# A change to a kernel

A Trainium2 kernel in raw Bass. Each change is traced through the code before it is run; then its result is given, and at the end why.

## The inputs

From the reference program:

~~~python
kernel_name = 'mk_vit_tower_cls_d1_tok_img512_r4_086c2f'
~~~

The reference program's inputs, by name, type and shape:

~~~text
x: float32 [64, 2, 104, 104]
cls_tok: float32 [1, 1, 128]
L0_tok_gamma: float32 [10, 104, 104]
L0_tok_beta: float32 [10, 104, 104]
L0_tok_W: float32 [128, 10, 8, 8]
L0_tok_b: float32 [128]
L0_attn_Wq: float32 [128, 128]
L0_attn_Wk: float32 [128, 128]
L0_attn_Wv: float32 [128, 128]
L0_attn_memory0: float32 [128, 128]
L0_ffn_W: float32 [7, 160, 160]
L0_ffn_b: float32 [7, 160]
~~~

## The kernel

This version passes the check below. Parts that the changes do not touch are left out, as marked.

~~~python
from contextlib import ExitStack
import concourse.bass as bass
from concourse import mybir
F32 = mybir.dt.float32
F32R = mybir.dt.float32r
ALU = mybir.AluOpType
ACT = mybir.ActivationFunctionType
AX = mybir.AxisListType
P = 128
B = 64
E = 128
S = 104
HALF = 4
N = S // (2 * HALF)
PATCHES = N * N
SHIFTS = 5
LR = 0.01
LN_EPS = 1e-5
TOK_EPS = 1e-7
PIXELS = 2 * SHIFTS * S * S
TILES = (PATCHES + 1) // 2
PER_GROUP = 4
GROUPS = (TILES + PER_GROUP - 1) // PER_GROUP
TOKENS = 2 * PER_GROUP
COLS = TOKENS * B
EARLY = 5
LEAD = 2
START = -LEAD * PER_GROUP
CONV_END = 71
ROW_SLOTS = 4
ROW = (N + N + 1) * B
RING = 2 * N
G_SLOTS = 10
VALUE_SLOTS = 8
STATE_SLOTS = 8
H_SLOTS = 5
H2_SLOTS = 6
OUT_SLOTS = 6
PRODUCTS = 3
TERM_ROWS = PRODUCTS * TOKENS * 2
STAT_CHUNKS = [(0, 16), (16, 16), (32, 20), (52, 16), (68, 16), (84, 12), (96, 8)]
STATS = [(0, 4, "mid", 3), (100, 4, "mid", 3), (0, 4, "edge", 2), (100, 4, "edge", 2),
         (4, 48, "edge", 3), (52, 44, "edge", 3), (96, 4, "edge", 3)] + [(4 * q, 4, "mid", 5) for q in range(1, 25)]
WQ, WK, WV, MEM, IDENT, SAME = range(6)
def tokens_of(g):
    return range(TOKENS * g, min(TOKENS * g + TOKENS, PATCHES))
def tiles_of(g):
    return range(PER_GROUP * g, min(PER_GROUP * g + PER_GROUP, TILES))
TOP, BOTTOM = 3, 1
LAST_ROW = N * (N - 1)
# ... lines 51 to 64 left out
def conv_items(g):
    return [(g, s, a, n) for s in range(SHIFTS) for a, n in pieces(g, s)]
LATE_ITEMS = [item for g in range(EARLY, GROUPS) for item in conv_items(g)]
LATE_COST = [n for _, _, _, n in LATE_ITEMS]
FIRST = (2, 2, 1, 1, 1, 1, 1, 1)
def late_item_step(i):
    if i < sum(FIRST):
        return START + next(k for k in range(len(FIRST)) if i < sum(FIRST[:k + 1]))
    return int(sum(LATE_COST[sum(FIRST):i]) / sum(LATE_COST[sum(FIRST):]) * CONV_END)
ITEM_STEPS = [late_item_step(i) for i in range(len(LATE_ITEMS))]
GROUP_STEP = {g: max(st for (gi, _, _, _), st in zip(LATE_ITEMS, ITEM_STEPS) if gi == g) for g in range(EARLY, GROUPS)}
def last_group_of_row(r):
    return (N * r + N - 1) // TOKENS
TAIL = PER_GROUP * (GROUPS - 4)
BACK = 4
def sum_step(t):
    return t - t % PER_GROUP + 1 + t % PER_GROUP // 2
def add_step(g):
    return PER_GROUP * g + 2 * PER_GROUP - 1
def affine_step(g):
    return add_step(g) + 1 + PER_GROUP
def finish_step(t):
    return affine_step(t // PER_GROUP) + 1 + t % PER_GROUP
LAST = GROUPS - 2
LAST_TILES = range(PER_GROUP * LAST, TILES)
EARLY_ROWS = 4
BY_SCALAR = ((2, 4), (3, 4), (4, 3))
BY_VECTOR = ((4, 4),)
ROW_4_TOKENS = {-7: (0, 5), -6: (5, 4), -4: (9, 4)}
EARLY_TOKENS = TOKENS * EARLY
CORNER = 3 * N
def pool_scales(r, s):
    return SHIFTS * (r - 1) + s + 1 - len([at for at in BY_SCALAR + BY_VECTOR if at <= (r, s)])
FIRST_SCALES = (-7, -5, -4, -3, -2)
def scale_step(r, s):
    if r == EARLY_ROWS:
        return FIRST_SCALES[s]
    g = last_group_of_row(r - 2)
    steps = [st for (gi, si, _, _), st in zip(LATE_ITEMS, ITEM_STEPS) if gi == g and si == s]
    return 1 + max(steps)
LATE_SCALES = [(r, s, scale_step(r, s)) for r in range(EARLY_ROWS, N) for s in range(SHIFTS)
               if (r, s) not in BY_SCALAR + BY_VECTOR + ((N - 1, BOTTOM + 1),)]
def tower(nc, x_rows, x_windows, first_offsets, first_gamma, gamma, beta, weight, top_weight, last_row, smalls, bias, owners, cls_tok,
          out, parked):
    with ExitStack() as ctx:
        def sb(name, shape, dtype=F32):
            return ctx.enter_context(nc.sbuf_tensor(name, shape, dtype))
        def pb(name):
            return ctx.enter_context(nc.psum_tensor(name, [P, 512], F32))
        def sem(name):
            return ctx.enter_context(nc.semaphore(name))
# ... lines 116 to 154 left out
        powers = sb("powers", [P, 12])
# ... lines 156 to 163 left out
        var = sb("var", [P, GROUPS + BACK, 2 * PER_GROUP + 1])
        rstd = sb("rstd", [P, GROUPS + BACK, 2 * PER_GROUP + 1])
# ... lines 166 to 173 left out
        h2 = [spare[:, (H_SLOTS + i) * width:(H_SLOTS + i + 1) * width] for i in range(H2_SLOTS)]
# ... lines 175 to 262 left out
        out_done = sem("out_done")
        h2_ready = sem("h2_ready")
        ln2_stats_ready = sem("ln2_stats_ready")
# ... lines 266 to 268 left out
        ln2_affine_ready = sem("ln2_affine_ready")
        result_ready = sem("result_ready")
        last_three_ready = sem("last_three_ready")
        pool_finished = sem("pool_finished")
        out_scaled = sem("out_scaled")
        pool_h2_ready = sem("pool_h2_ready")
        last_stored = sem("last_stored")
        def tile_no(t):
            return t + 2
        def states_to(t):
            return 1 + 2 * (t + 1)
        def gain_of(t):
            return ln2_gain[:, ln2_col(t):ln2_col(t) + 1]
        def shift_of(t):
            return ln2_shift[:, ln2_col(t):ln2_col(t) + 1]
        def out_bank(g):
            return {LAST - 1: turn_ps, LAST: conv_ps[0], LAST + 1: first_ps}.get(g, out_ps)
        def early_bank(g):
            return turn_ps if g == 0 else first_ps if g % 2 else second_ps
        def turn_bank(g):
            return turn_ps if g <= LAST else conv_ps[0]
        def vr_bank(t):
            if t in (1, 3):
                return second_ps
            if t in LAST_TILES[2:]:
                return second_ps if t % 2 else first_ps
            return conv_ps[1] if t >= TAIL + PER_GROUP and t % 2 == 0 else vr_ps
        def rho_of(t):
            return last_rstd[:, t - LAST_TILES[0]:t - LAST_TILES[0] + 1] if t in LAST_TILES else rstd[
                :, t // PER_GROUP, t % PER_GROUP:t % PER_GROUP + 1]
        def high_of(g):
            return last_high[:] if g > LAST else g_high[:, g % 2, 0:len(tiles_of(g)) * E]
        def low_of(g):
            return last_low[:] if g > LAST else g_low[:, g % 2, 0:len(tiles_of(g)) * E]
        def ln2_tiles(g):
            return LAST_TILES if g == LAST else tiles_of(g)
        def ln2_part(buf, g):
            return buf[:, g + BACK, PER_GROUP:PER_GROUP + len(ln2_tiles(g)) + (g == 0)]
        def banks_of(t):
            g = t // PER_GROUP
            if g == LAST - 1:
                return turn_ps, conv_ps[0]
            if g == LAST:
                return conv_ps[1], vr_ps
            return (second_ps, None) if g > LAST else (first_ps, second_ps)
        def ln2_col(t):
            return t if t < PER_GROUP else t + 1
        def ln2_cols(g):
            return ln2_col(ln2_tiles(g)[0]), ln2_col(ln2_tiles(g)[-1]) + (2 if g == 0 else 1)
        def last_cols(part):
            return (ln2_col(LAST_TILES[0]), ln2_col(LAST_TILES[3])) if part == 0 else (ln2_col(LAST_TILES[3]), ln2_col(TILES - 1) + 1)
        def last_part(buf, part):
            at = PER_GROUP + 3 * part
            return buf[:, LAST + BACK, at:at + 3 - part]
        def wait_scaled(eng, s, a, n):
            last = (a + n - 1) // N
            if a // N == 0:
                eng.wait_ge(scaled_first, s + 1)
            if a + n - 1 == CORNER:
                eng.wait_ge(corner_scaled, s + 1)
                last -= 1
            if (last, s) in BY_SCALAR:
                eng.wait_ge(scaled_by_scalar, BY_SCALAR.index((last, s)) + 1)
            elif (last, s) in BY_VECTOR:
                eng.wait_ge(scaled_by_vector, 1)
            elif last > 0:
                eng.wait_ge(scaled_rows, pool_scales(last, s))
        def wait_group(eng, g):
            if g < EARLY:
                eng.wait_ge(g_whole, g + 1)
            else:
                eng.wait_ge(g_ready, g + 1)
        def tile_of(buf, slots, t):
            at = (t % PER_GROUP) * E
            return buf[t // PER_GROUP % slots][:, at:at + E]
        def scale_shift(eng, r, s):
            offsets = (r if s < 3 else r - 1) % ROW_SLOTS
            right = N + (s - 1) % 2
            window = rows[:, r % ROW_SLOTS, 0:N] if s == 0 else rows[:, offsets, right:right + N]
            skip = 1 if r * N == CORNER else 0
            gains = gam_first[:, s] if r == 0 else gam[:, s, r * N + skip:r * N + N]
            if (r, s) == (N - 1, BOTTOM):
                gains = bottom[:, E:E + N]
            at = r % 2 * N
            return eng.tensor_tensor(scaled[:, s, at + skip:at + N], window[:, skip:N],
                                     gains.unsqueeze(2).to_broadcast([P, N - skip, B]), ALU.mult)
        block = ctx.enter_context(nc.Block())
        @block.sync
        def _(sp):
            def load_row(r):
                if r >= ROW_SLOTS:
                    sp.wait_ge(scaled_rows, pool_scales(r - 3, SHIFTS - 1))
                    sp.wait_ge(scaled_by_scalar, len([at for at in BY_SCALAR if at[0] <= r - 3]))
                    if r - 3 >= EARLY_ROWS:
                        sp.wait_ge(scaled_by_vector, 1)
                    if r - 3 >= CORNER // N:
                        sp.wait_ge(corner_scaled, SHIFTS)
                sp.dma_start(rows[:, r % ROW_SLOTS], x_windows[:, r]).then_inc(row_in[r % ROW_SLOTS], 16)
            def load_images(i):
                row, count = STAT_CHUNKS[i]
                sp.dma_start(images[:, row:row + count], x_rows[:, row:row + count]).then_inc(images_in[i], 16)
            def store(g):
                sp.wait_ge(result_ready, g + 1)
                if g in (LAST - 2, LAST - 1):
                    sp.wait_ge(pool_finished, g - LAST + 3)
                count = len(tiles_of(g))
                block_of = result[g % OUT_SLOTS].rearrange("p (k e) -> p k e", e=E)
                for half in range(2):
                    sp.dma_start(out[:, bass.ds(1 + TOKENS * g + half, count, 2)],
                                 block_of[half * B:half * B + B, 0:count]).then_inc(stored[g % OUT_SLOTS], 16)
            sp.dma_start(gam_first[:], first_gamma).then_inc(first_gamma_in, 16)
            sp.dma_start(rows[:, 0, 0:N], x_windows[:, 0, 0:N]).then_inc(row_in[0], 16)
            sp.dma_start(wt[:], weight).then_inc(weight_in, 16)
            sp.dma_start(rows[:, 0, N:2 * N + 1], x_windows[:, 0, N:2 * N + 1]).then_inc(first_right_in, 16)
# ... lines 383 to 411 left out
            for t in range(START, TAIL):
                if t == 0:
                    sp.dma_start(bottom[:], last_row).then_inc(bottom_in, 16)
                while next_row < N and (next_row - 3 < EARLY_ROWS or scale_step(next_row - 3, SHIFTS - 1) < t):
                    load_row(next_row)
                    next_row += 1
                for g in range(GROUPS):
                    if finish_step(PER_GROUP * g + PER_GROUP - 1) + 1 == t:
                        if g == 0:
                            sp.wait_ge(result_ready, 1)
                            sp.dma_start(out[:, 0], cls_result[B:P]).then_inc(cls_stored, 16)
                        store(g)
            for g in range(GROUPS):
                if finish_step(PER_GROUP * g + PER_GROUP - 1) + 1 >= TAIL and g < LAST:
                    store(g)
            sp.wait_ge(result_ready, LAST + 2)
            sp.wait_ge(last_three_ready, 1)
            at = (H_SLOTS + H2_SLOTS + LAST % OUT_SLOTS) * width
            sp.dma_start(out[:, bass.ds(1 + TOKENS * LAST, PER_GROUP + 1, 2)],
                         spare[0:B, at:at + (PER_GROUP + 1) * E].rearrange("p (k e) -> p k e", e=E)).then_inc(last_stored, 16)
            for i in range(OUT_SLOTS):
                sp.wait_ge(stored[i], 32 * len([g for g in range(LAST) if g % OUT_SLOTS == i]))
            sp.wait_ge(cls_stored, 16)
            sp.wait_ge(last_stored, 32)
        @block.tensor
        def _(pe):
            def conv(item):
                g, s, a, n = item
                if s == 0 and a == tokens_of(g)[0] and g >= 2:
                    pe.wait_ge(g_ready, g - 1)
                wait_scaled(pe, s, a, n)
                at, first = (a - tokens_of(g)[0]) * B, s == 0 and a == tokens_of(g)[0]
                held = wt[:, s]
                if s == TOP and a < N:
                    pe.wait_ge(top_in, 16)
                    held = top_wt[:]
# ... lines 448 to 459 left out
            def conv_shifts(g, a, z):
                for item in conv_items(g):
                    if a <= item[1] < z:
                        conv(item)
            def late_conv(t, half):
                share = [i for i, st in enumerate(ITEM_STEPS) if st == t]
                mid = (len(share) + 1) // 2
                for i in share[:mid] if half == 0 else share[mid:]:
                    conv(LATE_ITEMS[i])
            def early(g):
                if g > 2:
                    pe.wait_ge(g_whole, g - 1)
                pe.matmul(early_bank(g)[:, 0:COLS], terms[:, g], own_scales[:], start=True, stop=True).then_inc(early_terms, 1)
            def turn(g):
                wait_group(pe, g)
                if 0 < g <= LAST:
                    pe.wait_ge(h_ready, g)
                for i in range(len(tiles_of(g))):
                    last = pe.transpose(turn_bank(g)[:, i * E:i * E + E], g_t[:, g % G_SLOTS, i * E:i * E + E],
                                        small[:, IDENT])
                last.then_inc(turned, 1)
            def vr(t):
                g, at = t // PER_GROUP, (t % PER_GROUP) * E
                pe.wait_ge(low_ready, g + 1)
                if t == 1:
                    pe.wait_ge(g_whole, EARLY)
                if t in LAST_TILES[2:4]:
                    pe.wait_ge(state_ready, states_to(TAIL + 3))
                else:
                    pe.wait_ge(vr_ready, tile_no(t) - (2 if t >= TAIL + PER_GROUP or 0 < t < PER_GROUP else 1))
                for i, (x, w) in enumerate(((low_of(g), w_high), (high_of(g), w_low), (high_of(g), w_high))):
                    last = pe.matmul(vr_bank(t)[:, 0:2 * E], x[:, at:at + E], w[:], start=(i == 0), stop=(i == 2))
                last.then_inc(vr_done, 1)
            def products(g):
                tiles = tiles_of(g)
                pe.wait_ge(vr_ready, tile_no(tiles[-1]))
                for t in tiles:
                    at, slot = (t % PER_GROUP) * E, t % VALUE_SLOTS
# ... lines 498 to 500 left out
                    if t < TILES - 1:
                        second = pe.matmul(second_bank[:, at:at + E], values[B:P, slot, 0], values[B:P, slot, 1], start=True,
                                           stop=True, skip_group_check=True)
                first.then_inc(first_done, len(tiles))
                if tiles[-1] < TILES - 1:
                    second.then_inc(second_done, len(tiles))
            def reads(g):
                tiles = tiles_of(g)
                for t in tiles:
                    at = (t % PER_GROUP) * E
                    pe.wait_ge(state_ready, min(states_to(t), states_to(TILES - 1) - 1))
                    for half in range(2 if t < TILES - 1 else 1):
                        a = half * B
                        last = pe.matmul(out_bank(g)[a:a + B, at:at + E], g_t[:, g % G_SLOTS, at + a:at + a + B],
                                         state[:, t % STATE_SLOTS, half], start=True, stop=True, skip_group_check=True)
                last.then_inc(out_done, len(tiles))
            def step(t):
                g, i = t // PER_GROUP, t % PER_GROUP
                if t == START:
                    late_conv(t, 0)
                if i == 0 and g + LEAD < GROUPS:
                    turn(g + LEAD)
                if t > START:
                    late_conv(t, 0)
                if t + PER_GROUP >= 0:
                    vr(t + PER_GROUP)
                if t == TAIL - 1:
                    turn(LAST)
                if t in (START + 1, START + 2):
                    early(t - START + 2)
                late_conv(t, 1)
                if i == 0 and g >= 0:
                    if g > 0:
                        pe.wait_ge(state_ready, states_to(t - 1))
                    products(g)
                    if g > 0:
                        pe.wait_ge(h2_ready, tile_no(t - PER_GROUP - 1))
                        reads(g - 1)
            def tail():
# ... lines 540 to 546 left out
                vr(TAIL + 6)
                pe.wait_ge(h2_ready, tile_no(TAIL - PER_GROUP - 1))
                reads(g - 1)
                vr(TAIL + 7)
# ... lines 551 to 555 left out
                vr(TAIL + 11)
                pe.wait_ge(h2_ready, tile_no(TAIL - 1))
                reads(g)
                products(LAST)
# ... lines 560 to 628 left out
        def _(act):
            def group_out(g):
                cols = len(tokens_of(g)) * B
                if g < EARLY:
                    act.wait_ge(conv_step, SHIFTS * (g + 1))
                else:
                    act.wait_ge(group_done, g - EARLY + 1)
                if g >= G_SLOTS:
                    act.wait_ge(out_done, tile_no(tiles_of(g - G_SLOTS)[-1]))
                act.copy(g_t[:, g % G_SLOTS, 0:cols], conv_ps[g % 2][:, 0:cols]).then_inc(g_ready, 1)
            def scale_token(t, s):
                r, j = t // N, t % N
                window = rows[:, r % ROW_SLOTS, j] if s == 0 else rows[
                    :, (r if s < 3 else r - 1) % ROW_SLOTS, N + (s - 1) % 2 + j]
                return act.activation(scaled[:, s, t % RING], window, ACT.Identity, scale=gam[:, s, t:t + 1])
            def scale_here(r, s):
                for j in range(1 if r * N == CORNER else 0, N):
                    last = scale_part(r, s, j)
                last.then_inc(scaled_by_scalar, 1)
            def scale_part(r, s, j):
                act.wait_ge(row_in[r % ROW_SLOTS], 16 * (r // ROW_SLOTS + 1))
                act.wait_ge(gamma_in, 16)
                act.wait_ge(conv_step, SHIFTS * last_group_of_row(r - 2) + s + 1)
                return scale_token(r * N + j, s)
            def high(g):
                wait_group(act, g)
                if 2 <= g <= LAST:
                    act.wait_ge(vr_done, tile_no(tiles_of(g - 2)[-1]))
                act.copy(high_of(g), g_t[:, g % G_SLOTS, 0:len(tiles_of(g)) * E]).then_inc(high_ready, 1)
            def rows_out(g):
                act.wait_ge(turned, g + 1)
                if g >= H_SLOTS:
                    act.wait_ge(h2_ready, tile_no(tiles_of(g - H_SLOTS)[-1]))
                cols = len(tiles_of(g)) * E
                act.activation(h[g % H_SLOTS][:, 0:cols], turn_bank(g)[:, 0:cols], ACT.Identity,
                               scale=moments[:, 4:5]).then_inc(h_ready, 1)
            def values_out(t):
                act.wait_ge(vr_done, tile_no(t))
                act.wait_ge(rho_ready, min(t // PER_GROUP, LAST) + 2)
                act.activation(values[:, t % VALUE_SLOTS].rearrange("p a e -> p (a e)"), vr_bank(t)[:, 0:2 * E], ACT.Identity,
                               scale=rho_of(t)).then_inc(vr_ready, 1)
            def finish(t):
                g = t // PER_GROUP
                act.wait_ge(ln2_affine_ready, LAST + 2 if t in LAST_TILES[3:] else min(g, LAST) + 1)
                if t == tiles_of(g)[0] and g >= OUT_SLOTS:
                    act.wait_ge(stored[g % OUT_SLOTS], 32 * (g // OUT_SLOTS))
                return act.activation(tile_of(result, OUT_SLOTS, t), tile_of(h2, H2_SLOTS, t), ACT.Identity,
                                      scale=gain_of(t), bias=shift_of(t))
            def finish_next(t):
                last = finish(t)
                if t % PER_GROUP == PER_GROUP - 1:
                    last.then_inc(result_ready, 1)
            def out_copy(t):
                g, at = t // PER_GROUP, (t % PER_GROUP) * E
                act.wait_ge(out_done, tile_no(tiles_of(g)[-1]))
                act.activation(tile_of(h2, H2_SLOTS, t), out_bank(g)[:, at:at + E], ACT.Identity,
                               scale=rho_of(t)).then_inc(out_scaled, 1)
            def finish_cls():
                act.wait_ge(ln2_affine_ready, 1)
                act.activation(cls_result[:], cls_h2[:], ACT.Identity, scale=ln2_gain[:, PER_GROUP:PER_GROUP + 1],
                               bias=ln2_shift[:, PER_GROUP:PER_GROUP + 1])
            def step(t):
                g, i = t // PER_GROUP, t % PER_GROUP
                if i == 0 and g + LEAD < GROUPS:
                    high(g + LEAD)
                if t < 0 and i == 0:
                    rows_out(g + LEAD)
                if t + PER_GROUP >= 0:
                    values_out(t + PER_GROUP)
                if t >= 0 and i == 0 and g + LEAD < GROUPS:
                    rows_out(g + LEAD)
                if t in ROW_4_TOKENS:
                    first, count = ROW_4_TOKENS[t]
                    for j in range(first, first + count):
                        last = scale_part(EARLY_ROWS, SHIFTS - 2, j)
                    if first + count == N:
                        last.then_inc(scaled_by_scalar, 1)
                if t == finish_step(0):
                    finish_cls()
                for k in range(TILES):
                    if finish_step(k) == t < TAIL - 2:
                        finish_next(k)
                for done, st in GROUP_STEP.items():
                    if st == t:
                        group_out(done)
            def tail():
# ... lines 715 to 721 left out
                values_out(TAIL + 7)
                finish_next(TAIL - 15)
                values_out(LAST_TILES[0])
                finish_next(TAIL - 14)
                finish_next(TAIL - 13)
                for t in LAST_TILES[1:4]:
                    values_out(t)
                finish_next(TAIL - 12)
                for t in range(TAIL, TAIL + 4):
                    out_copy(t)
                for t in range(TAIL - 11, TAIL - 8):
                    finish_next(t)
                for t in range(TAIL + 4, TAIL + 8):
                    out_copy(t)
                values_out(LAST_TILES[4])
                for t in range(TAIL - 8, TAIL):
                    finish_next(t)
                finish(TAIL)
                finish(TAIL + 1).then_inc(result_ready, 1)
                finish(TAIL + 4)
                finish(TAIL + 5)
                finish(TAIL + 6).then_inc(result_ready, 1)
                act.wait_ge(stored[LAST % OUT_SLOTS], 32 * (LAST // OUT_SLOTS))
                finish(LAST_TILES[0])
                finish(LAST_TILES[1])
                finish(LAST_TILES[4]).then_inc(result_ready, 2)
                act.wait_ge(result_ready, LAST + 2)
                act.wait_ge(last_three_ready, 1)
                act.dma_start(out[:, bass.ds(2 + TOKENS * LAST, PER_GROUP, 2)],
                              result[LAST % OUT_SLOTS].rearrange("p (k e) -> p k e", e=E)[B:P]).then_inc(last_stored, 16)
            act.dma_start(cls_col[:], cls_tok.rearrange("(e o) -> e o", o=1)).then_inc(cls_in, 16)
            act.dma_start(cls_h[B:P], cls_tok.partition_broadcast(B)).then_inc(cls_in, 16)
            act.wait_ge(owners_zero, 1)
            act.dma_start(own[0:TERM_ROWS], owners).then_inc(owners_in, 16)
            act.dma_start(bias_col[:], bias.rearrange("(e o) -> e o", o=1)).then_inc(owners_in, 16)
            act.wait_ge(zeros_ready, 1)
# ... lines 758 to 762 left out
            act.wait_ge(ones_ready, 1)
            act.activation(center[:], small[:, IDENT], ACT.Identity, bias=powers[:, 11:12]).then_inc(centered, 1)
            act.wait_ge(weight_means_ready, 3)
            for i, (w, dst) in enumerate(((WQ, wq_c), (WK, wk_c))):
# ... lines 767 to 809 left out
        def _(dve):
            def whole(g):
                dve.wait_ge(early_terms, g + 1)
                dve.wait_ge(g_ready, g + 1)
                dve.tensor_tensor(g_t[:, g % G_SLOTS], early_bank(g)[:, 0:COLS], g_t[:, g % G_SLOTS],
                                  ALU.add).then_inc(g_whole, 1)
            def ln1_stats_of(t):
                g = t // PER_GROUP
                dve.wait_ge(h_ready, g + 1)
                op = dve.bn_stats(ln1_stats[:, t + 1], tile_of(h, H_SLOTS, t))
                if t == tiles_of(g)[-1]:
                    op.then_inc(ln1_stats_ready, 1)
            def first_state(t):
                dve.wait_ge(first_done, t + 1)
                if t >= STATE_SLOTS:
                    dve.wait_ge(out_done, tile_no(t - STATE_SLOTS))
                dve.wait_ge(state_ready, states_to(t - 1))
                at = (t % PER_GROUP) * E
                dve.tensor_tensor(state[:, t % STATE_SLOTS, 0], banks_of(t)[0][:, at:at + E], state[:, (t - 1) % STATE_SLOTS, 1],
                                  ALU.add).then_inc(state_ready, 1)
            def second_state(t):
                dve.wait_ge(second_done, t + 1)
                dve.wait_ge(state_ready, states_to(t) - 1)
                at = (t % PER_GROUP) * E
                dve.tensor_tensor(state[:, t % STATE_SLOTS, 1], banks_of(t)[1][:, at:at + E], state[:, t % STATE_SLOTS, 0],
                                  ALU.add).then_inc(state_ready, 1)
            def ln1_moments(tiles):
                dve.wait_ge(ln1_stats_ready, tiles[-1] // PER_GROUP + 2)
                for t in tiles:
                    last = dve.bn_aggr(ln1_mv[:, t + 1], ln1_stats[:, t + 1])
                last.then_inc(ln1_mv_ready, 1)
            def ln1_variance(tiles, to):
                a, z = tiles[0] + 1, tiles[-1] + 2
                dve.wait_ge(ln1_mv_ready, min(tiles[0] // PER_GROUP, LAST) + 2)
                dve.tensor_scalar(to, ln1_mv[:, a:z, 1], powers[:, 10:11], moments[:, 3:4], ALU.add,
                                  ALU.mult).then_inc(ln1_var_ready, 1)
            def add_out(t):
                g, at, a = t // PER_GROUP, (t % PER_GROUP) * E, P if t < TILES - 1 else B
                bank = out_bank(g)
                dve.wait_ge(out_done, tile_no(tiles_of(g)[-1]))
                if t % PER_GROUP == 0 and g >= H2_SLOTS:
                    dve.wait_ge(result_ready, g - H2_SLOTS + 1)
                dve.scalar_tensor_tensor(tile_of(h2, H2_SLOTS, t)[0:a], bank[0:a, at:at + E], rho_of(t)[0:a],
                                         tile_of(h, H_SLOTS, t)[0:a], ALU.mult, ALU.add).then_inc(h2_ready, 1)
            def ln2_stats_of(t):
                if TAIL <= t < LAST_TILES[0]:
                    dve.wait_ge(pool_h2_ready, t // PER_GROUP - TAIL // PER_GROUP + 1)
                else:
                    dve.wait_ge(h2_ready, tile_no(t if t < TAIL else t - 2 * PER_GROUP))
                dve.bn_stats(ln2_stats[:, ln2_col(t)], tile_of(h2, H2_SLOTS, t)).then_inc(ln2_stats_ready, 1)
            def finish_here(t):
                return dve.tensor_scalar(tile_of(result, OUT_SLOTS, t), tile_of(h2, H2_SLOTS, t), gain_of(t), shift_of(t),
                                         ALU.mult, ALU.add)
            def add_cls():
                dve.wait_ge(out_done, 1)
                dve.scalar_tensor_tensor(cls_h2[B:P], out_ps[B:P, 0:E], cls_rho[B:P], cls_h[B:P], ALU.mult,
                                         ALU.add).then_inc(h2_ready, 1)
            def cls_stats():
                dve.wait_ge(h2_ready, 1)
                dve.bn_stats(ln2_stats[:, PER_GROUP], cls_h2[:]).then_inc(ln2_stats_ready, 1)
            def group_stats(g):
                for t in tiles_of(g):
                    ln2_stats_of(t)
            def ln2_moments(g, part=0):
                a, z = ln2_cols(g) if g < LAST else last_cols(part)
                dve.wait_ge(ln2_stats_ready, z)
                for c in range(a, z):
                    last = dve.bn_aggr(ln2_mv[:, c], ln2_stats[:, c])
                last.then_inc(ln2_mv_ready, 1)
            def ln2_variance(g, part=0):
                a, z = ln2_cols(g) if g < LAST else last_cols(part)
                dve.wait_ge(ln2_mv_ready, g + 1 + part)
                to = ln2_part(var, g) if g < LAST else last_part(var, part)
                dve.tensor_scalar(to, ln2_mv[:, a:z, 1], LN_EPS, None, ALU.add).then_inc(ln2_var_ready, 1)
            def ln2_affine(g, part=0):
                a, z = ln2_cols(g) if g < LAST else last_cols(part)
                roots = ln2_part(rstd, g) if g < LAST else last_part(rstd, part)
                if g < LAST - BACK:
                    dve.wait_ge(rho_ready, g + BACK + 2)
                else:
                    dve.wait_ge(ln2_rstd_ready, g - (LAST - BACK) + 1 + part)
                dve.scalar_tensor_tensor(ln2_gain[:, a:z], unit[:, 0:z - a], 1.0, roots, ALU.mult, ALU.add)
                dve.scalar_tensor_tensor(ln2_shift[:, a:z], ln2_mv[:, a:z, 0], -1.0, roots, ALU.mult,
                                         ALU.mult).then_inc(ln2_affine_ready, 1)
            def step(t):
                g, i = t // PER_GROUP, t % PER_GROUP
                ahead = g + LEAD
                fresh = [] if ahead >= GROUPS else list(tiles_of(ahead)[0:3] if i == 1 else tiles_of(ahead)[3:] if i == 2 else [])
                for k in range(TILES):
                    if sum_step(k) == t:
                        first_state(k)
                        if fresh:
                            ln1_stats_of(fresh.pop(0))
                        if k < TILES - 1:
                            second_state(k)
                        if fresh:
                            ln1_stats_of(fresh.pop(0))
                for k in fresh:
                    ln1_stats_of(k)
                if t == -3:
                    add_cls()
                if t == -2:
                    cls_stats()
                for k in range(GROUPS):
                    if add_step(k) == t - 1:
                        group_stats(k)
                for k in range(GROUPS):
                    if add_step(k) == t:
                        for m in tiles_of(k):
                            add_out(m)
                for k in range(GROUPS):
                    if add_step(k) == t - 1:
                        ln2_moments(k)
                        ln2_variance(k)
                if i == 2 and ahead < GROUPS:
                    ln1_moments(tiles_of(ahead))
                    ln1_variance(tiles_of(ahead), var[:, ahead, 0:PER_GROUP])
                if t in (START + 1, START + 2):
                    whole(t - START + 2)
                if t == -2:
                    for r, s in BY_VECTOR:
                        dve.wait_ge(row_in[r % ROW_SLOTS], 16 * (r // ROW_SLOTS + 1))
                        dve.wait_ge(gamma_in, 16)
                        dve.wait_ge(conv_step, SHIFTS * last_group_of_row(r - 2) + s + 1)
                        scale_shift(dve, r, s).then_inc(scaled_by_vector, 1)
                for k in range(GROUPS):
                    if affine_step(k) == t:
                        ln2_affine(k)
            def tail():
# ... lines 939 to 959 left out
                for t in range(TAIL - 4, TAIL):
                    add_out(t)
                first_state(TAIL + 4)
                ln2_stats_of(TAIL - 4)
                second_state(TAIL + 4)
                ln2_stats_of(TAIL - 3)
                first_state(TAIL + 5)
                ln2_stats_of(TAIL - 2)
                second_state(TAIL + 5)
                ln2_stats_of(TAIL - 1)
                first_state(TAIL + 6)
                ln2_moments(g - 1)
                second_state(TAIL + 6)
                ln2_variance(g - 1)
                first_state(TAIL + 7)
                second_state(TAIL + 7)
                first_state(LAST_TILES[0])
                second_state(LAST_TILES[0])
                ln2_affine(g - 1)
                first_state(LAST_TILES[1])
                ln2_stats_of(TAIL)
                second_state(LAST_TILES[1])
                ln2_stats_of(TAIL + 1)
                first_state(LAST_TILES[2])
                ln2_stats_of(TAIL + 2)
                second_state(LAST_TILES[2])
                ln2_stats_of(TAIL + 3)
                first_state(LAST_TILES[3])
                ln2_moments(g)
                second_state(LAST_TILES[3])
                ln2_variance(g)
                first_state(LAST_TILES[4])
                group_stats(g + 1)
                ln2_affine(g)
                ln2_moments(g + 1)
                ln2_variance(g + 1)
                for t in LAST_TILES[0:3]:
                    add_out(t)
                for t in LAST_TILES[0:3]:
                    ln2_stats_of(t)
                ln2_affine(g + 1)
                ln2_moments(LAST, 0)
                ln2_variance(LAST, 0)
                for t in LAST_TILES[3:]:
                    add_out(t)
                for t in LAST_TILES[3:]:
                    ln2_stats_of(t)
                ln2_moments(LAST, 1)
                ln2_variance(LAST, 1)
                ln2_affine(LAST, 0)
                dve.wait_ge(ln2_affine_ready, LAST + 1)
                dve.wait_ge(stored[LAST % OUT_SLOTS], 32 * (LAST // OUT_SLOTS))
                finish_here(LAST_TILES[2])
                ln2_affine(LAST, 1)
                dve.wait_ge(ln2_affine_ready, LAST + 2)
                finish_here(LAST_TILES[3]).then_inc(last_three_ready, 1)
            dve.memset(zeros[:], 0.0).then_inc(zeros_ready, 1)
            dve.memset(cls_t[:], 0.0).then_inc(cls_padded, 1)
            dve.memset(cls_h[0:B], 0.0)
            dve.memset(cls_h2[0:B], 0.0)
            dve.memset(scale_cols[:], 0.0).then_inc(scale_cols_zero, 1)
            dve.memset(var[:], 1.0)
            dve.memset(unit, 1.0)
            dve.memset(own[:], 0.0).then_inc(owners_zero, 1)
            dve.memset(powers[:, 10:11], LN_EPS)
            dve.memset(powers[:, 11:12], -1.0 / E).then_inc(ones_ready, 1)
            dve.wait_ge(zeros_ready, 1)
            dve.tensor_copy(picks[:].rearrange("p g k a r -> p (g k a) r"), zeros[0:EARLY_TOKENS, 0:TERM_ROWS].unsqueeze(
# ... lines 1028 to 1048 left out
            dve.wait_ge(ln1_mv_ready, 1)
            dve.tensor_scalar(cls_var[:], ln1_mv[:, 0, 1:2], LN_EPS, None, ALU.add).then_inc(ln1_var_ready, 1)
            dve.wait_ge(picks_ready, 1)
            for kind in range(2):
# ... lines 1053 to 1082 left out
            dve.wait_ge(stats_step, 2)
            dve.tensor_reduce(sums[:, 0:1], stat_tmp[:, 0], AX.X, ALU.add).then_inc(sums_ready, 1)
            dve.tensor_tensor(stat_tmp[:, 1], stats[:, :, 1], stat_tmp[:, 0], ALU.mult).then_inc(stats_step, 1)
            dve.wait_ge(stats_step, 3)
            dve.tensor_tensor(stat_tmp[:, 0], weighted, stat_tmp[:, 1], ALU.add).then_inc(stats_step, 1)
            dve.wait_ge(stats_step, 4)
            dve.tensor_reduce(sums[:, 1:2], stat_tmp[:, 0], AX.X, ALU.add).then_inc(sums_ready, 1)
            both = out_ps[:, 2 * E:2 * E + 2]
            dve.wait_ge(image_sums_done, 1)
# ... lines 1092 to 1117 left out
        def _(pool):
            def scale(r, s):
                if s == 0:
                    pool.wait_ge(row_in[r % ROW_SLOTS], 16 * (r // ROW_SLOTS + 1))
                if r >= 2:
                    pool.wait_ge(conv_step, SHIFTS * last_group_of_row(r - 2) + s + 1)
                if (r, s) == (N - 1, BOTTOM):
                    pool.wait_ge(bottom_in, 16)
                scale_shift(pool, r, s).then_inc(scaled_rows, 2 if (r, s) == (N - 1, BOTTOM) else 1)
            def low(g):
                pool.wait_ge(high_ready, g + 1)
                pool.tensor_tensor(low_of(g), g_t[:, g % G_SLOTS, 0:len(tiles_of(g)) * E], high_of(g),
                                   ALU.subtract).then_inc(low_ready, 1)
            def power(g):
                back, cols = g - BACK, PER_GROUP
                pool.wait_ge(ln1_var_ready, g + 2)
                if back >= 0:
                    pool.wait_ge(ln2_var_ready, back + 1)
                    cols = 2 * PER_GROUP + (back == 0)
                pool.tensor_tensor(rstd[:, g, 0:cols], var[:, g, 0:cols], powers[:, 0:cols], ALU.pow).then_inc(rho_ready, 1)
            def add_outs(g):
                pool.wait_ge(out_scaled, tiles_of(g)[-1] - TAIL + 1)
                pool.tensor_tensor(h2[g % H2_SLOTS], h2[g % H2_SLOTS], h[g % H_SLOTS], ALU.add).then_inc(pool_h2_ready, 1)
            def finish_here(t):
                g = t // PER_GROUP
                pool.wait_ge(ln2_affine_ready, g + 1)
                pool.wait_ge(stored[g % OUT_SLOTS], 32 * (g // OUT_SLOTS))
                return pool.tensor_scalar(tile_of(result, OUT_SLOTS, t), tile_of(h2, H2_SLOTS, t), gain_of(t), shift_of(t),
                                          ALU.mult, ALU.add)
            def ln2_power(g):
                pool.wait_ge(ln2_var_ready, g + 1)
                pool.tensor_tensor(ln2_part(rstd, g), ln2_part(var, g), powers[:, 0:PER_GROUP],
                                   ALU.pow).then_inc(ln2_rstd_ready, 1)
            def last_power(part):
                pool.wait_ge(ln2_var_ready, LAST + 1 + part)
                pool.tensor_tensor(last_part(rstd, part), last_part(var, part), powers[:, 0:3 - part],
                                   ALU.pow).then_inc(ln2_rstd_ready, 1)
            def step(t):
                g, i = t // PER_GROUP, t % PER_GROUP
                if i == 0 and g + LEAD < GROUPS:
                    low(g + LEAD)
                if i == 3 and g + LEAD < GROUPS:
                    power(g + LEAD)
                for r, s, st in LATE_SCALES:
                    if st == t:
                        scale(r, s)
            def tail():
                ln2_power(LAST - 4)
                low(LAST)
                pool.wait_ge(ln1_var_ready, LAST + 2)
                pool.tensor_tensor(last_rstd[:], last_var[:], powers[:, 0:PER_GROUP + 1], ALU.pow).then_inc(rho_ready, 1)
                low(LAST + 1)
                ln2_power(LAST - 3)
                add_outs(TAIL // PER_GROUP)
                add_outs(TAIL // PER_GROUP + 1)
                ln2_power(LAST - 2)
                ln2_power(LAST - 1)
                finish_here(TAIL + 2)
                finish_here(TAIL + 3).then_inc(pool_finished, 1)
                last_power(0)
                finish_here(TAIL + 7).then_inc(pool_finished, 1)
                last_power(1)
            pool.memset(powers[:, 0:9], -0.5)
            pool.memset(powers[:, 9:10], 0.5).then_inc(consts_ready, 1)
            for a, z in ((0, 2), (2, 4), (4, 5), (5, 6), (6, 7), (7, len(STATS))):
                _, n_rows, cols, w = STATS[a]
                count = n_rows * (S - 2 * HALF if cols == "mid" else 2 * HALF)
                pool.memset(stat_w[:, 0, 2 * a:2 * z], float(w * count // 2))
                last = pool.memset(stat_w[:, 1, 2 * a:2 * z], float(w))
            last.then_inc(consts_ready, 1)
            pool.wait_ge(gamma_in, 16)
            for r in range(1, EARLY_ROWS):
                for s in range(SHIFTS):
                    if r == 2 and s == 0:
                        pool.wait_ge(consts_ready, 2)
                        pool.wait_ge(ln1_var_ready, 1)
                        pool.tensor_tensor(cls_rho[:], cls_var[:], powers[:, 0:1], ALU.pow).then_inc(rho_ready, 1)
                    if r == EARLY_ROWS - 1 and s == 1:
                        pool.wait_ge(image_var_ready, 1)
                        pool.tensor_tensor(moments[:, 4:6], moments[:, 3:4].to_broadcast([P, 2]), powers[:, 8:10],
                                           ALU.pow).then_inc(image_power_ready, 1)
                    if (r, s) not in BY_SCALAR:
# ... lines 1200 to 1203 left out
def kernel(x, cls_tok, L0_tok_gamma, L0_tok_beta, L0_tok_W, L0_tok_b, L0_attn_Wq, L0_attn_Wk, L0_attn_Wv,
# ... lines 1205 to 1208 left out
    def windows(a):
        m = a.shape[0]
        a = a.reshape(m, 2, N, 2, HALF, N, 2, HALF)
        return a.transpose(3, 6, 1, 4, 7, 0, 2, 5).reshape(P, m, N, N)
# ... lines 1213 to 1234 left out
    arrays = {
# ... lines 1236 to 1246 left out
        "owners": np.tile(np.repeat(np.eye(TOKENS, dtype=np.float32), 2, axis=0), (PRODUCTS, 1)),
# ... lines 1248 to 1251 left out
    for name, a in arrays.items():
        in_map[name] = np.ascontiguousarray(a)
        args.append(nc.dram_tensor(name, in_map[name].shape, F32, kind="ExternalInput").ap())
    args.append(nc.dram_tensor("out", (B, PATCHES + 1, E), F32, kind="ExternalOutput").ap())
    args.append(nc.dram_tensor("parked", (PATCHES, 2, 2, E), F32, kind="Internal").ap())
# ... lines 1257 to 1259 left out
~~~

## The check

Each version is built for the chip and then run in the instruction-level simulator with its race detector on. The run must end, and the outputs must be finite and agree with the reference within bounds. A version can fail by a data race, a semaphore race, a deadlock, NaN or inf, wrong values, a read of memory that it has not written, or a refusal by the build. The simulator fills memory that was never written with NaN and refuses most reads of bytes that still belong to an earlier tile.

## Change 1, to the kernel above

~~~diff
--- before.py
+++ after.py
@@ -87,6 +87,7 @@
     return affine_step(t // PER_GROUP) + 1 + t % PER_GROUP
 LAST = GROUPS - 2
 LAST_TILES = range(PER_GROUP * LAST, TILES)
+BY_POOL = LAST - 4
 EARLY_ROWS = 4
 BY_SCALAR = ((2, 4), (3, 4), (4, 3))
 BY_VECTOR = ((4, 4),)
@@ -316,10 +317,10 @@
         def ln2_cols(g):
             return ln2_col(ln2_tiles(g)[0]), ln2_col(ln2_tiles(g)[-1]) + (2 if g == 0 else 1)
         def last_cols(part):
-            return (ln2_col(LAST_TILES[0]), ln2_col(LAST_TILES[3])) if part == 0 else (ln2_col(LAST_TILES[3]), ln2_col(TILES - 1) + 1)
+            return (ln2_col(LAST_TILES[0]), ln2_col(LAST_TILES[3])) if part == 1 else (ln2_col(LAST_TILES[3]), ln2_col(TILES - 1) + 1)
         def last_part(buf, part):
-            at = PER_GROUP + 3 * part
-            return buf[:, LAST + BACK, at:at + 3 - part]
+            at = PER_GROUP + 3 * (1 - part)
+            return buf[:, LAST + BACK, at:at + 2 + part]
         def wait_scaled(eng, s, a, n):
             last = (a + n - 1) // N
             if a // N == 0:
@@ -368,9 +369,10 @@
                 row, count = STAT_CHUNKS[i]
                 sp.dma_start(images[:, row:row + count], x_rows[:, row:row + count]).then_inc(images_in[i], 16)
             def store(g):
-                sp.wait_ge(result_ready, g + 1)
-                if g in (LAST - 2, LAST - 1):
-                    sp.wait_ge(pool_finished, g - LAST + 3)
+                if g != BY_POOL:
+                    sp.wait_ge(result_ready, g + 1 if g < BY_POOL else g)
+                if g in (BY_POOL, LAST - 1):
+                    sp.wait_ge(pool_finished, 1 if g == BY_POOL else 2)
                 count = len(tiles_of(g))
                 block_of = result[g % OUT_SLOTS].rearrange("p (k e) -> p k e", e=E)
                 for half in range(2):
@@ -424,7 +426,7 @@
             for g in range(GROUPS):
                 if finish_step(PER_GROUP * g + PER_GROUP - 1) + 1 >= TAIL and g < LAST:
                     store(g)
-            sp.wait_ge(result_ready, LAST + 2)
+            sp.wait_ge(result_ready, LAST + 1)
             sp.wait_ge(last_three_ready, 1)
             at = (H_SLOTS + H2_SLOTS + LAST % OUT_SLOTS) * width
             sp.dma_start(out[:, bass.ds(1 + TOKENS * LAST, PER_GROUP + 1, 2)],
@@ -669,7 +671,7 @@
                                scale=rho_of(t)).then_inc(vr_ready, 1)
             def finish(t):
                 g = t // PER_GROUP
-                act.wait_ge(ln2_affine_ready, LAST + 2 if t in LAST_TILES[3:] else min(g, LAST) + 1)
+                act.wait_ge(ln2_affine_ready, LAST + 2 if t in LAST_TILES[0:3] else min(g, LAST) + 1)
                 if t == tiles_of(g)[0] and g >= OUT_SLOTS:
                     act.wait_ge(stored[g % OUT_SLOTS], 32 * (g // OUT_SLOTS))
                 return act.activation(tile_of(result, OUT_SLOTS, t), tile_of(h2, H2_SLOTS, t), ACT.Identity,
@@ -734,18 +736,18 @@
                 for t in range(TAIL + 4, TAIL + 8):
                     out_copy(t)
                 values_out(LAST_TILES[4])
-                for t in range(TAIL - 8, TAIL):
+                for t in range(TAIL - 4, TAIL):
                     finish_next(t)
-                finish(TAIL)
-                finish(TAIL + 1).then_inc(result_ready, 1)
+                for t in LAST_TILES[0:3]:
+                    out_copy(t)
+                for t in range(TAIL, TAIL + 4):
+                    finish_next(t)
                 finish(TAIL + 4)
-                finish(TAIL + 5)
-                finish(TAIL + 6).then_inc(result_ready, 1)
+                finish(TAIL + 5).then_inc(result_ready, 1)
                 act.wait_ge(stored[LAST % OUT_SLOTS], 32 * (LAST // OUT_SLOTS))
-                finish(LAST_TILES[0])
-                finish(LAST_TILES[1])
-                finish(LAST_TILES[4]).then_inc(result_ready, 2)
-                act.wait_ge(result_ready, LAST + 2)
+                finish(LAST_TILES[4])
+                finish(LAST_TILES[0]).then_inc(result_ready, 2)
+                act.wait_ge(result_ready, LAST + 1)
                 act.wait_ge(last_three_ready, 1)
                 act.dma_start(out[:, bass.ds(2 + TOKENS * LAST, PER_GROUP, 2)],
                               result[LAST % OUT_SLOTS].rearrange("p (k e) -> p k e", e=E)[B:P]).then_inc(last_stored, 16)
@@ -847,15 +849,17 @@
                 g, at, a = t // PER_GROUP, (t % PER_GROUP) * E, P if t < TILES - 1 else B
                 bank = out_bank(g)
                 dve.wait_ge(out_done, tile_no(tiles_of(g)[-1]))
-                if t % PER_GROUP == 0 and g >= H2_SLOTS:
+                if (t % PER_GROUP == 0 or t == LAST_TILES[3]) and g >= H2_SLOTS:
                     dve.wait_ge(result_ready, g - H2_SLOTS + 1)
+                if t == LAST_TILES[3]:
+                    dve.wait_ge(out_scaled, LAST_TILES[3] - TAIL)
                 dve.scalar_tensor_tensor(tile_of(h2, H2_SLOTS, t)[0:a], bank[0:a, at:at + E], rho_of(t)[0:a],
                                          tile_of(h, H_SLOTS, t)[0:a], ALU.mult, ALU.add).then_inc(h2_ready, 1)
             def ln2_stats_of(t):
-                if TAIL <= t < LAST_TILES[0]:
+                if TAIL <= t < LAST_TILES[3]:
                     dve.wait_ge(pool_h2_ready, t // PER_GROUP - TAIL // PER_GROUP + 1)
                 else:
-                    dve.wait_ge(h2_ready, tile_no(t if t < TAIL else t - 2 * PER_GROUP))
+                    dve.wait_ge(h2_ready, tile_no(t if t < TAIL else t - (LAST_TILES[3] - TAIL)))
                 dve.bn_stats(ln2_stats[:, ln2_col(t)], tile_of(h2, H2_SLOTS, t)).then_inc(ln2_stats_ready, 1)
             def finish_here(t):
                 return dve.tensor_scalar(tile_of(result, OUT_SLOTS, t), tile_of(h2, H2_SLOTS, t), gain_of(t), shift_of(t),
@@ -872,7 +876,7 @@
                     ln2_stats_of(t)
             def ln2_moments(g, part=0):
                 a, z = ln2_cols(g) if g < LAST else last_cols(part)
-                dve.wait_ge(ln2_stats_ready, z)
+                dve.wait_ge(ln2_stats_ready, z if g < LAST else ln2_col(LAST_TILES[0]) + (2 if part == 0 else len(LAST_TILES)))
                 for c in range(a, z):
                     last = dve.bn_aggr(ln2_mv[:, c], ln2_stats[:, c])
                 last.then_inc(ln2_mv_ready, 1)
@@ -977,42 +981,41 @@
                 second_state(LAST_TILES[0])
                 ln2_affine(g - 1)
                 first_state(LAST_TILES[1])
+                second_state(LAST_TILES[1])
+                first_state(LAST_TILES[2])
                 ln2_stats_of(TAIL)
-                second_state(LAST_TILES[1])
+                second_state(LAST_TILES[2])
                 ln2_stats_of(TAIL + 1)
-                first_state(LAST_TILES[2])
+                first_state(LAST_TILES[3])
                 ln2_stats_of(TAIL + 2)
-                second_state(LAST_TILES[2])
+                second_state(LAST_TILES[3])
                 ln2_stats_of(TAIL + 3)
-                first_state(LAST_TILES[3])
+                first_state(LAST_TILES[4])
                 ln2_moments(g)
-                second_state(LAST_TILES[3])
                 ln2_variance(g)
-                first_state(LAST_TILES[4])
                 group_stats(g + 1)
                 ln2_affine(g)
                 ln2_moments(g + 1)
                 ln2_variance(g + 1)
-                for t in LAST_TILES[0:3]:
-                    add_out(t)
-                for t in LAST_TILES[0:3]:
-                    ln2_stats_of(t)
-                ln2_affine(g + 1)
-                ln2_moments(LAST, 0)
-                ln2_variance(LAST, 0)
                 for t in LAST_TILES[3:]:
                     add_out(t)
                 for t in LAST_TILES[3:]:
                     ln2_stats_of(t)
+                ln2_moments(LAST, 0)
+                ln2_variance(LAST, 0)
+                for t in LAST_TILES[0:3]:
+                    ln2_stats_of(t)
                 ln2_moments(LAST, 1)
                 ln2_variance(LAST, 1)
+                ln2_affine(g + 1)
                 ln2_affine(LAST, 0)
                 dve.wait_ge(ln2_affine_ready, LAST + 1)
                 dve.wait_ge(stored[LAST % OUT_SLOTS], 32 * (LAST // OUT_SLOTS))
-                finish_here(LAST_TILES[2])
+                finish_here(LAST_TILES[3])
                 ln2_affine(LAST, 1)
                 dve.wait_ge(ln2_affine_ready, LAST + 2)
-                finish_here(LAST_TILES[3]).then_inc(last_three_ready, 1)
+                finish_here(LAST_TILES[2])
+                finish_here(LAST_TILES[1]).then_inc(last_three_ready, 1)
             dve.memset(zeros[:], 0.0).then_inc(zeros_ready, 1)
             dve.memset(cls_t[:], 0.0).then_inc(cls_padded, 1)
             dve.memset(cls_h[0:B], 0.0)
@@ -1136,8 +1139,10 @@
                     cols = 2 * PER_GROUP + (back == 0)
                 pool.tensor_tensor(rstd[:, g, 0:cols], var[:, g, 0:cols], powers[:, 0:cols], ALU.pow).then_inc(rho_ready, 1)
             def add_outs(g):
-                pool.wait_ge(out_scaled, tiles_of(g)[-1] - TAIL + 1)
-                pool.tensor_tensor(h2[g % H2_SLOTS], h2[g % H2_SLOTS], h[g % H_SLOTS], ALU.add).then_inc(pool_h2_ready, 1)
+                cols = (len(tiles_of(g)) if g < LAST else 3) * E
+                pool.wait_ge(out_scaled, PER_GROUP * g + cols // E - TAIL)
+                pool.tensor_tensor(h2[g % H2_SLOTS][:, 0:cols], h2[g % H2_SLOTS][:, 0:cols], h[g % H_SLOTS][:, 0:cols],
+                                   ALU.add).then_inc(pool_h2_ready, 1)
             def finish_here(t):
                 g = t // PER_GROUP
                 pool.wait_ge(ln2_affine_ready, g + 1)
@@ -1150,7 +1155,7 @@
                                    ALU.pow).then_inc(ln2_rstd_ready, 1)
             def last_power(part):
                 pool.wait_ge(ln2_var_ready, LAST + 1 + part)
-                pool.tensor_tensor(last_part(rstd, part), last_part(var, part), powers[:, 0:3 - part],
+                pool.tensor_tensor(last_part(rstd, part), last_part(var, part), powers[:, 0:2 + part],
                                    ALU.pow).then_inc(ln2_rstd_ready, 1)
             def step(t):
                 g, i = t // PER_GROUP, t % PER_GROUP
@@ -1167,16 +1172,19 @@
                 pool.wait_ge(ln1_var_ready, LAST + 2)
                 pool.tensor_tensor(last_rstd[:], last_var[:], powers[:, 0:PER_GROUP + 1], ALU.pow).then_inc(rho_ready, 1)
                 low(LAST + 1)
+                for t in tiles_of(BY_POOL):
+                    last = finish_here(t)
+                last.then_inc(pool_finished, 1)
                 ln2_power(LAST - 3)
                 add_outs(TAIL // PER_GROUP)
                 add_outs(TAIL // PER_GROUP + 1)
                 ln2_power(LAST - 2)
+                add_outs(LAST)
                 ln2_power(LAST - 1)
-                finish_here(TAIL + 2)
-                finish_here(TAIL + 3).then_inc(pool_finished, 1)
                 last_power(0)
+                last_power(1)
+                finish_here(TAIL + 6)
                 finish_here(TAIL + 7).then_inc(pool_finished, 1)
-                last_power(1)
             pool.memset(powers[:, 0:9], -0.5)
             pool.memset(powers[:, 9:10], 0.5).then_inc(consts_ready, 1)
             for a, z in ((0, 2), (2, 4), (4, 5), (5, 6), (6, 7), (7, len(STATS))):
~~~

### Trace

1. Hunks, in order. N=13, TILES=85, GROUPS=22, LAST=20, TAIL=72, LAST_TILES=80..84.
 - `BY_POOL`=16, tiles 64..67.
 - `last_cols`, `last_part`: the two parts of the last tiles swap.
 - SP `store`: new `result_ready` and `pool_finished` values. The final SP wait becomes LAST+1=21.
 - ACT `finish`: which last tiles need `ln2_affine_ready` 22.
 - ACT tail: group 16 dropped, `out_copy` of 80..82 added, group 18 finished entirely here, 84 and 80 last.
 - DVE `add_out`: waits for tile 83. `ln2_stats_of`, `ln2_moments`: new counts.
 - DVE tail: states moved earlier, part 0 is tiles 83 and 84, `ln2_affine(19)` is later.
 - Pool `add_outs`: partial width. `last_power`: widths.
 - Pool tail: group 16 finish, `add_outs(20)`, finishes of 78 and 79.

2. Part geometry. `ln2_col(t)`=t+1. Part 0 is columns 84:86 (tiles 83, 84) and part 1 is 81:84 (tiles 80..82). `at = PER_GROUP + 3 * (1 - part)` gives 7 with size 2, so 7:9, and 4 with size 3, so 4:7. The last dimension is 9 and row 24 of 26 exists. `powers[:, 0:2 + part]` and `unit[:, 0:z - a]` have widths 2 and 3. Shapes agree and the parts are disjoint.

3. `result_ready`. ACT increments for groups 0..15 give 16, group 17 gives 17, `finish_next(75)` gives 18, `finish(77)` gives 19, and `finish(80)` adds 2 for 21. SP waits g+1 through g=15, then 17, 18, 19 for groups 17, 18, 19, and 21 at the end. The ACT self-wait is also 21. Group 16 uses `pool_finished` 1 after tile 67; group 19 uses 2 after tile 79, with 76 and 77 covered by `result_ready` 19. Every tile has exactly one finisher: 57..63 and 68..77 on ACT in the tail, 64..67 and 78, 79 on Pool, 80 and 84 on ACT, 81..83 on DVE. `finish_step(k)`=k+13 < 70 covers k up to 56.

4. Do older readers of `result_ready` still mean what they did? `add_out` waits g-5. Tile 83 waits 15, so group 14 is finished, the previous owner of h2 slot 2. Tile 84 waits 16, so group 15 is finished, owner of slot 3. Both lie below the skipped group. Group 16's h2 slot 4 would next belong to group 22, which does not exist. Closed.

5. Result slots. Pool's group 16 writes slot 4 after `stored[4]` >= 64, groups 4 and 10. Group 17 waits `stored[5]` >= 64. `finish(72)` and `finish(76)` wait 96 on slots 0 and 1. Slot 2 waits 96 on both DVE and ACT, group 14. `finish(84)` waits `stored[3]` >= 96. No store reads a slot being rewritten.

6. Can the new `out_copy(80..82)` collide on a bank? `out_bank(20)` is `conv_ps[0]`. ACT reads its first three tiles after `out_done` 85. DVE reads the fourth in `add_out(83)`, the same bank. The Trainium skill's PSUM page says even two readers on one bank and quadrant collide. The new wait is `out_scaled` >= 83-72=11, and 72..79 give 8 with 80..82 giving 11, so ACT is finished. Tile 84 reads `first_ps`, after `out_done` 86. `first_state(84)` reads `second_ps`. The earlier `second_state` reads of `conv_ps[0]` for 76..79 precede `reads(20)` through its `state_ready` wait. Closed.

7. h2 slot 2 cols 0:3E: DVE's old statistics precede the affine that ACT's `finish(56..59)` awaited. Pool's `add_outs(20)` waits 80+3-72=11 and touches only 0:384, so DVE's 384:512 is disjoint. The operands are SBUF, legal for Pool. Its `h` slot 0 was filled by `rows_out(20)` on ACT, before the copies; nothing later uses slot 0. `rho_of(80)` is covered by `rho_ready` 22 awaited in `values_out(80)`.

8. Statistic counts. `h2_ready` is 73 after tile 71; 83 gives 74 and 84 gives 75. `tile_no(83-11)`=74 and `tile_no(73)`=75 match. Tiles 80..82 wait `pool_h2_ready` 3, the third `add_outs`. `ln2_moments(20,0)` waits 81+2=83: 81 columns through tile 79 plus 83 and 84. Part 1 waits 86. `ln2_mv_ready` 21, 22 and `ln2_var_ready` 21, 22 follow queue order. `ln2_rstd_ready` is 1..4 for groups 16..19, then 5 and 6, matching affine waits.

9. Cycle hunt, early part. Pool finishes group 16 before `ln2_power(17)`. That finish needs affine 16, whose root is `ln2_power(16)`, first in the Pool tail. The DVE call for affine 16 is in omitted tail lines; the printed remainder starts at affine 17, and the count for affine 17 must include it earlier. DVE affine 17 then needs `ln2_rstd_ready` 2, supplied after Pool's finish. It needs nothing from affine 17. No loop appears.

10. Middle. `ln2_stats_of(72)` needs `add_outs(18)`, then `out_scaled` 4, then `reads(18)`, which PE issues before `products(LAST)`. It needs no state of 82 or 83. ACT's `values_out(84)` precedes `finish_next(68)`, so PE can form `products(21)`. ACT's 68..71 need affine 17 only, already behind DVE by tile 81. `out_copy(80)` needs `reads(20)`, hence `second_state(83)`, which sits behind only statistics 72..74.

11. Late. `add_outs(20)` waits ACT 11; `ln2_power(18)` before it needs variance 18 only, which DVE issues before `add_out(83)`. DVE statistics 80..82 then pass. Variance (20,1) precedes `ln2_affine(19)`, so Pool's `last_power(1)`, placed before finishes 78 and 79, is satisfied without them. ACT 76 waits affine 20 only after its copies are out. `store(19)` waits both parties. Closed.

12. Last outputs. `finish(84)` waits affine 21, written by part 0; `finish(80)` waits 22, part 1. DVE's 83 waits 21 and its 82, 81 wait 22. `last_three_ready` rides on 81, last in DVE's FIFO. The two final DMAs wait 21 and 1, so all five tiles are present, and `last_stored` reaches 32.

13. Could an omitted wait need more than the new `h2_ready` total of 75, formerly 78? The omitted PE lines are not visible. The old order put `add_out(80)` behind `out_done` 85, and the remaining PE work, `reads(21)` in `first_ps`, has no need of it. Nothing printed asks more than 75.

14. Weighing: no failure follows from printed lines. The riskiest new access is the shared `conv_ps[0]` read by ACT and DVE, closed by `dve.wait_ge(out_scaled, LAST_TILES[3] - TAIL)`. The residual risk is an omitted tail wait. The forecast is a pass.

Verdict before the run: it passes the check (chance of passing: 90 in 100).

### Result

The version passed the check.

## Why change 1 passed

A near version failed with a data race:

~~~text
PsumBankConflict: PSUM bank conflict (core 0): DVE READ(conv0) and the earlier Activation READ(conv0) both use PSUM bank 0, partitions 0-31, and nothing orders them: the earlier instruction is Activation instruction #295 and engine DVE is only synchronized with Activation instructions through #288.
Prior Instruction I-2633 : ACT Activation wait:S[out_done]>=85 out=[dt.float32@images_set+3840:[[10816, 128], [1, 128]]] in=[dt.float32@conv0_set+256:[[512, 128], [1, 128]], 0, dt.float32@last_rstd_set+2:[[5, 128], [1, 1]], 0] func=ActivationFunctionType.Identity  update:S[out_scaled]++1
[cut]
~~~

From that version to this one:

~~~diff
--- before.py
+++ after.py
@@ -852,4 +852,6 @@
                 if (t % PER_GROUP == 0 or t == LAST_TILES[3]) and g >= H2_SLOTS:
                     dve.wait_ge(result_ready, g - H2_SLOTS + 1)
+                if t == LAST_TILES[3]:
+                    dve.wait_ge(out_scaled, LAST_TILES[3] - TAIL)
                 dve.scalar_tensor_tensor(tile_of(h2, H2_SLOTS, t)[0:a], bank[0:a, at:at + E], rho_of(t)[0:a],
                                          tile_of(h, H_SLOTS, t)[0:a], ALU.mult, ALU.add).then_inc(h2_ready, 1)
~~~

The change gives tiles 80 to 82 of group 20 to ACT's `out_copy` and leaves tile 83 to DVE's `add_out`. Both read `out_bank(20)`, which is `conv_ps[0]`. Both wait for `out_done` >= 85, which orders each reader after PE but not the two readers against each other.

The line that orders them is `dve.wait_ge(out_scaled, LAST_TILES[3] - TAIL)`. The threshold is 83 - 72 = 11: tiles 72 to 79 give 8 increments and tiles 80 to 82 give three more. DVE therefore reads columns 384 to 511 only after ACT has finished its third copy.

The near version lacks just that wait. Its message names DVE READ(conv0) against the ACT read at `conv0_set+256` that updates `out_scaled`, which is tile 82. It says DVE is synchronized with ACT only through #288. Counting back from #295 over copies 80 to 82 and finishes 68 to 71, #288 is likely `values_out(84)`, which DVE reaches through `first_done`.

The deciding rule is in the message and in the Trainium skill's PSUM page: two engines may not touch one bank and quadrant together, even when both read different columns. Before the change DVE alone read this output bank for all of group 20. A chip run of the near version was not run; the PSUM page measures such read pairs as raising `PSUM_COLLISION`.

The trace in hindsight. The forecast was right. Step 6 decided it: it asked whether the new copies collide with `add_out(83)` on `conv_ps[0]` and closed this with the count 11, the wait whose absence fails the near version. Recounted, the `result_ready` total of 21, the `h2_ready` total of 75, the statistics thresholds 83 and 86, and the `ln2_rstd_ready` values 1 to 6 all hold. Steps 9 and 13 rested partly on left-out tail lines: the DVE call for affine 16, and whether an unseen wait asks `h2_ready` for more than 75. The pass shows that neither stopped the simulated run.

To carry over. When a change splits the evacuation of one PSUM bank between two engines, check that a wait orders the two readers against each other, with its count recomputed; a shared wait on the producer does not, even for disjoint columns.
